# A change to a kernel

A Trainium2 kernel in raw Bass for eight cores. Each change is traced through the code before it is run; then its result is given, and at the end why.

## The inputs

From the reference program:

~~~python
kernel_name = 'mk_sandwich_d1_jaxref_4096_65b789'
def setup_inputs(seed: int = 0):
    np.random.seed(seed)
    _w = jnp.asarray
    def _L0_attn_setup():
        import jax, jax.numpy as jnp
        import numpy as np
        IN_FEATURES = 4096
        OUT_FEATURES = 4096
        WEIGHT_SPARSITY = 0.9
        key = jax.random.key(seed)
        kx, kw, km, kb = jax.random.split(key, 4)
        x = jax.random.normal(kx, (4, 2048, IN_FEATURES), dtype=jnp.float32)
        dense_w = jax.random.normal(kw, (OUT_FEATURES, IN_FEATURES), dtype=jnp.float32)
        mask = jax.random.uniform(km, (OUT_FEATURES, IN_FEATURES)) >= WEIGHT_SPARSITY
        weight = dense_w * mask.astype(jnp.float32)
        bias = jax.random.uniform(kb, (OUT_FEATURES,), dtype=jnp.float32)
        return {'x': x, 'weight': weight, 'bias': bias}
    _L0_attn_in = _L0_attn_setup()
    def _L0_ffn_setup():
        import jax, jax.numpy as jnp
        import numpy as np
        B, S, D, O, E, R = (2, 4096, 4096, 4096, 8, 16)
        TOP_K = 2
        SCALING = 32.0 / 16.0
        key = jax.random.key(seed)
        k = jax.random.split(key, 6)
        x = jax.random.normal(k[0], (B, S, D), dtype=jnp.float32)
        W_base = jax.random.normal(k[1], (O, D), dtype=jnp.float32) * 0.02
        b_base = jax.random.normal(k[2], (O,), dtype=jnp.float32) * 0.02
        W_router = jax.random.normal(k[3], (E, D), dtype=jnp.float32) * 0.01
        lora_A = jax.random.normal(k[4], (E, R, D), dtype=jnp.float32) * (1.0 / np.sqrt(D))
        lora_B = jax.random.normal(k[5], (E, O, R), dtype=jnp.float32) * 0.02
        return {'x': x, 'W_base': W_base, 'b_base': b_base, 'W_router': W_router, 'lora_A': lora_A, 'lora_B': lora_B}
    _L0_ffn_in = _L0_ffn_setup()
    _d = {
        "L0_attn_x": _L0_attn_in["x"],
        "L0_attn_weight": _L0_attn_in["weight"],
        "L0_attn_bias": _L0_attn_in["bias"],
        "L0_ffn_W_base": _L0_ffn_in["W_base"],
        "L0_ffn_b_base": _L0_ffn_in["b_base"],
        "L0_ffn_W_router": _L0_ffn_in["W_router"],
        "L0_ffn_lora_A": _L0_ffn_in["lora_A"],
        "L0_ffn_lora_B": _L0_ffn_in["lora_B"],
    }
    _x0 = _d["L0_attn_x"]
    _d["L0_attn_x"] = jax.random.normal(jax.random.fold_in(jax.random.key(seed), 1), (4, 4096, 4096), dtype=_x0.dtype)
    del _x0
    return _d
~~~

## The kernel

This version passes the check below. Parts that the changes do not touch are left out, as marked.

~~~python
import numpy as np
from contextlib import ExitStack
import concourse.bass as bass
import concourse.mybir as mybir
from concourse.bass_utils import run_bass_kernel_spmd
F32 = mybir.dt.float32
BF16 = mybir.dt.bfloat16
AF = mybir.ActivationFunctionType
ALU = mybir.AluOpType
AX = mybir.AxisListType
D = 4096
TOK = 2048
C = 512
KT = D // 128
OC = D // 128
G2 = 1024
NG = KT // 2
NCORES = 8
EPS = 1e-5
SCALING = 2.0
HPOS = 30
SKEW = 12
SCR_A = 16
SCR_F = 12
FOLD = True
HILO = True
PRE = True
HEAD = False
LAG = 2 if HEAD else 0
PA = 12
FIN_A = PA + 1
FIN_B = 2 * PA + 2
P2A = list(range(14, 22))
NW = 5
NX = 3
NZ = 2
NQ = 2
def build_steps():
    steps = []
    def stage(s, kind, order, pair, lora_pair):
        ls = 0
        for oc in order:
            if lora_pair is not None and ls == HPOS:
                steps.append((s, ls, "H", 0, lora_pair))
                ls += 1
            steps.append((s, ls, kind, oc, pair))
            ls += 1
    plain = list(range(OC))
    stage(0, "A", plain, (0, 1), None)
    stage(1, "A", plain[OC - SCR_A:] + plain[:OC - SCR_A], (2, 3), (0, 1))
    stage(2, "F", plain, (0, 1), (2, 3))
    ls = 0
    for oc in range(OC - SKEW):
        steps.append((3, ls, "F", oc, (2, 3)))
        ls += 1
    for c in (2, 3):
        for oc in range(OC - SKEW, OC):
            steps.append((3, ls, "F", oc, (c,)))
            ls += 1
    return steps
STEPS = build_steps()
NSTEP = len(STEPS)
def build_units():
    units = [[] for _ in STEPS]
    of, place, n = {}, {}, 0
    for i, (s, ls, kind, oc, chunks) in enumerate(STEPS):
        if kind == "H":
            continue
        pairs = [(c, oc) for c in chunks]
        if FOLD and i < 2:
            pairs = [(i, 0), (i, 1)]
        if FOLD and i in (2, 3):
            pairs = [(i - 2, 2), (i - 2, 3)]
        for c, o in pairs:
            k = place.get((kind, c), 0)
            place[(kind, c)] = k + 1
            units[i].append((n, c, o, k))
            of[(kind, c, k)] = n
            n += 1
    return units, of
UNITS, UNIT_OF = build_units()
POS = {(st[0], o): u[3] for st, us in zip(STEPS, UNITS) for u in us for o in (u[2],)}
UNITS_BY = [sum(len(u) for u in UNITS[:i + 1]) for i in range(NSTEP)]
H_BY = [sum(1 for st in STEPS[:i + 1] if st[2] == "H") for i in range(NSTEP)]
FIRST = 2 if FOLD else 0
BG = {0: (2, 3), 1: (0, 1), 2: (2, 3), 3: (0, 1)}
def build_nc():
    nc = bass.Bass("TRN2", target_bir_lowering=False)
    xd = nc.dram_tensor("xT", [4, 8, 128, 2048], F32, kind="ExternalInput").ap()
    wA = nc.dram_tensor("wA", [OC, 2, 128, 2048], F32, kind="ExternalInput").ap()
    wF = nc.dram_tensor("wF", [OC, 2, 128, 2176], F32, kind="ExternalInput").ap()
    aT = nc.dram_tensor("aT", [2, 128, 2176], F32, kind="ExternalInput").ap()
    bi = nc.dram_tensor("bi", [128, 64], F32, kind="ExternalInput").ap()
    idm = nc.dram_tensor("idm", [128, 128], F32, kind="ExternalInput").ap()
    outd = nc.dram_tensor("out", [4, NG, 128, G2], F32, kind="ExternalOutput").ap()
    yd = nc.dram_tensor("yd", [4, NG, 128, G2], F32, kind="Internal").ap()
    zd = nc.dram_tensor("zd", [2, 4, NG, 128, G2], BF16, kind="Internal").ap()
    wsA = nc.dram_tensor("wsA", [max(SCR_A, 1), 2, 128, 2048], BF16, kind="Internal").ap()
    wsF = nc.dram_tensor("wsF", [max(SCR_F, 1), 2, 128, 2176], BF16, kind="Internal").ap()
    with ExitStack() as _es:
        def sb(name, shape, dt):
            return _es.enter_context(nc.sbuf_tensor(name, shape, dt))
        def ps(name):
            return _es.enter_context(nc.psum_tensor(name, [128, C], F32))
        def sem(name):
            return _es.enter_context(nc.semaphore(name))
        def sems(name, n):
            return [sem(f"{name}{i}") for i in range(n)]
        U = [sb(f"U{c}_", [128, KT * C], BF16) for c in range(4)]
        W = [sb(f"w{i}_", [128, 2176], BF16) for i in range(NW)]
        zst = [[sb(f"zst{p}{i}_", [128, G2], BF16) for i in range(2)] for p in range(2)]
        sqe = [sb(f"sqe{i}_", [128, C], BF16) for i in range(4)]
        accS = [sb(f"accS{p}_", [128, C], F32) for p in range(2)]
        accQ = [sb(f"accQ{p}_", [128, C], F32) for p in range(2)]
        bgS = sb("bgS", [128, C], F32)
        bgQ = sb("bgQ", [128, C], F32)
        xr = [sb(f"xr{i}_", [128, G2], F32) for i in range(NX)]
        zr = [sb(f"zr{i}_", [128, G2], BF16) for i in range(NZ)]
        sqb = [sb(f"sqb{i}_", [128, G2], BF16) for i in range(NQ)]
# ... lines 120 to 137 left out
        P = [ps(f"P{i}_") for i in range(4)]
# ... lines 139 to 148 left out
        mm_unit = sem("mm_unit")
        z_ev = sem("z_ev")
        acc_ok = sem("acc_ok")
        z_out = [sems(f"z_out{p}_", 2) for p in range(2)]
        xr_in = sems("xr_in", NX)
        xr_out = sems("xr_out", NX)
        zr_in = sems("zr_in", NZ)
        y_ok = sem("y_ok")
        bg_a = sem("bg_a")
# ... lines 158 to 179 left out
        def col(t, k):
            return t[:, k * C:(k + 1) * C]
        def grp(t, g):
            return t[:, g * G2:(g + 1) * G2]
        def two(t):
            return t.rearrange("p (a c) -> p a c", c=C)
        def y_early(g):
            t = U[2 if g < NG // 2 else 0][:].bitcast(F32)
            return t[:, g % (NG // 2) * G2:(g % (NG // 2) + 1) * G2]
        def both(row):
            return row[:].unsqueeze(1).to_broadcast([128, 2, C])
        LN = {}
        for s, kind in ((-1, "x"), (0, "x"), (1, "z"), (1, "y"), (2, "z"), (2, "y"),
                        (3, "z")):
            pair = (0, 1) if s == -1 else BG[s]
            for c in pair:
                LN[(s, kind, c)] = len(LN)
        LN[(4, "z", 2)] = len(LN)
        LN[(4, "z", 3)] = len(LN)
        RING = {}
# ... lines 200 to 206 left out
        YN = dict(RING)
        for g in range(NG):
            YN.setdefault((4, 3, g), len(YN))
        SQ = {}
        for s, pair in ((-1, (0, 1)), (0, (2, 3)), (1, (0, 1)), (2, (2, 3))):
            for c in pair:
                for g in range(NG):
                    SQ[(s, c, g)] = len(SQ)
        def pass1(s, ls):
            a, b = BG[s]
            if 1 <= ls <= PA:
                return [(a, g) for g in range(NG * (ls - 1) // PA, NG * ls // PA)]
            if FIN_A < ls < FIN_B:
                q = ls - FIN_A
                return [(b, g) for g in range(NG * (q - 1) // PA, NG * q // PA)]
            return []
        def pass2(s, ls):
            a, b = BG[s]
            if ls in P2A:
                k = P2A.index(ls)
                return [(a, g) for g in range(NG * k // len(P2A), NG * (k + 1) // len(P2A))]
            if FIN_B <= ls < FIN_B + 4:
                return [(b, 4 * (ls - FIN_B) + g) for g in range(4)]
            return []
        END2 = OC
        def outs(ls):
            if 1 <= ls <= 8:
                return [(3, 0, 2 * (ls - 1)), (3, 0, 2 * ls - 1)]
            if 9 <= ls <= 16:
                return [(3, 1, 2 * (ls - 9)), (3, 1, 2 * ls - 17)]
            if SKEW and ls > END2:
                g = 2 * (ls - END2 - 1)
                return [(4, 2, g), (4, 2, g + 1)] if g < NG else []
            return []
        def early_in(ls):
            if END2 < ls <= END2 + NG // 2:
                return [ls - END2 - 1]
            if END2 + NG // 2 < ls:
                k = NG // 2 + 3 * (ls - END2 - NG // 2 - 1)
                return range(k, min(k + 3, NG))
            return []
        LEFT = []
        done = [r for ls in range(OC + SKEW) for r in outs(ls)]
        for c in (2, 3):
            for g in range(NG):
                if (4, c, g) not in done:
                    LEFT.append((4, c, g))
        def kept(i):
            s, ls, kind, oc, chunks = STEPS[i]
            return s == 0 and oc >= OC - SCR_A or kind == "F" and s == 2 and oc >= OC - SCR_F
        KEPT_BY = {}
        for i in range(NSTEP):
            for j in (2 * i, 2 * i + 1):
                KEPT_BY[j] = (KEPT_BY.get(j - NW, 0)) + kept(i)
        def tensor_program(t):
            def stats(s, kind, c):
                n = LN[(s, kind, c)]
                p = c % 2
                if n >= 2:
                    t.wait_ge(st_a, n - 1)
                    t.wait_ge(var_ok, n - 1)
                if HILO:
                    if kind == "y":
                        t.matmul(psM[p][:], onesf[32 * c:32 * c + 1, :],
                                 mxrow[32 * c:32 * c + 1, :], start=True, stop=True)
                    t.wait_ge(hl_ok, n - 1)
                    if kind != "y":
                        for j in range(2):
                            t.matmul(psM[p][:], onesb[:], col(sqb[0], j), start=(j == 0),
                                     stop=(j == 1))
                    for j in range(2):
                        m = t.matmul(psE[p][:], onesb[:], col(sqb[1], j), start=(j == 0),
                                     stop=(j == 1))
                    m.then_inc(st_pe, 1)
                elif kind == "y":
                    t.matmul(psM[p][:], onesf[32 * c:32 * c + 1, :], mxrow[32 * c:32 * c + 1, :],
                             start=True, stop=True)
                    t.wait_ge(bgq_ok, SQ[(s, c, NG - 1)] + 1 - 2 * NG)
                    t.matmul(psE[p][:], onesf[:], bgQ[:], start=True,
                             stop=True).then_inc(st_pe, 1)
                elif kind == "x":
                    t.wait_ge(bgq_ok, SQ[(s, c, NG - 1)] + 1 - 2 * NG)
                    t.matmul(psM[p][:], onesf[:], bgS[:], start=True, stop=True)
                    t.matmul(psE[p][:], onesf[:], bgQ[:], start=True,
                             stop=True).then_inc(st_pe, 1)
                else:
                    t.wait_ge(acc_ok, UNIT_OF[("A" if s == 1 or s == 2 and c > 1 else "F",
                                               c, OC - 1)] + 1)
                    t.matmul(psM[p][:], onesf[:], accS[p][:], start=True, stop=True)
                    t.matmul(psE[p][:], onesf[:], accQ[p][:], start=True,
                             stop=True).then_inc(st_pe, 1)
            def head_stats(c):
                p = c % 2
                for g in range(NG):
                    n = SQ[(-1, c, g)]
                    t.wait_ge(bg_a, n + 1)
                    for j in range(2):
                        k = 2 * g + j
                        t.matmul(psM[p][:], onesb[:], col(U[c], k),
                                 start=(k == 0), stop=(k == KT - 1))
                        m = t.matmul(psE[p][:], onesb[:], col(sqb[n % NQ], j),
                                     start=(k == 0), stop=(k == KT - 1))
                    m.then_inc(hd_pe, 1)
            def head_raw(c):
                p = c % 2
                for g in range(NG + LAG):
                    if g < NG:
                        if g % 2 == 0:
                            t.wait_ge(ux_in[c][g // 2], 16)
                        for k in (2 * g, 2 * g + 1):
                            for o in range(2):
# ... lines 318 to 325 left out
                                if k == KT - 1:
                                    m.then_inc(mm_unit, 1)
                    if g >= LAG:
                        n = SQ[(-1, c, g - LAG)]
                        t.wait_ge(bg_a, n + 1)
                        if HEAD and c == 0 and g - LAG == NG - 1:
                            t.wait_ge(hs_ok, 1)
                            t.matmul(psM[p][:], onesf[:], bgS[:], start=True, stop=True)
                        for j in range(2):
                            k = 2 * (g - LAG) + j
                            if not (HEAD and c == 0):
                                t.matmul(psM[p][:], onesb[:], col(U[c], k),
                                         start=(k == 0), stop=(k == KT - 1))
# ... lines 339 to 346 left out
                                             W[2 * o + k // 16][:, k % 16 * 128:
                                                                (k % 16 + 1) * 128],
                                             onesb[:, 0:1], start=(k == 0), stop=(k == KT - 1))
                        m.then_inc(ws_pe, 1)
            def half(i, kh, chunk_no):
                s, ls, kind, oc, chunks = STEPS[i]
                j = 2 * i + kh
                c = chunks[chunk_no]
                wt = W[j % NW]
                if kind == "H":
                    bank = psE[c % 2]
                else:
                    n = UNIT_OF[(kind, c, POS[(s, oc)])]
                    bank = P[n % 4]
                    if kh == 0 and n >= 4:
                        t.wait_ge(z_ev, n - 3)
                if chunk_no == 0 or i == FIRST:
                    t.wait_ge(w_in[j % NW], 16 * (j // NW + 1))
                for q in range(16):
                    k = 16 * kh + q
                    if i == FIRST and k % 2 == 0:
                        t.wait_ge(u_ok, NG * c + k // 2 + 1)
                    m = t.matmul(bank[:], wt[:, q * 128:(q + 1) * 128], col(U[c], k),
                                 start=(k == 0), stop=(k == KT - 1 and kind != "F"))
                last = chunk_no == len(chunks) - 1
                if kind == "H":
                    return
                if kh == 0:
                    if last:
                        m.then_inc(w_half, 1)
                elif kind == "A":
                    m.then_inc(mm_unit, 1)
                elif kind == "F":
                    t.matmul(bank[:], wt[:, 2048:2176], hp[c][:], start=False,
                             stop=True).then_inc(mm_unit, 1)
            def gated(c):
                for ii in (2, 3):
                    t.wait_ge(z_ev, UNIT_OF[("A", c, ii)] - 3)
                for kh in range(2):
                    for q in range(16):
                        k = 16 * kh + q
                        if k % 2 == 0:
                            t.wait_ge(u_ok, NG * c + k // 2 + 1)
                        for ii in (2, 3):
                            m = t.matmul(P[UNIT_OF[("A", c, ii)] % 4][:],
                                         W[(2 * ii + kh) % NW][:, q * 128:(q + 1) * 128],
                                         col(U[c], k), start=(k == 0), stop=(k == KT - 1))
                            if k == 15:
                                m.then_inc(w_half, 1)
                            if k == KT - 1:
                                m.then_inc(mm_unit, 1)
            def logits(i, c, last):
                for tt in range(4):
                    e = (c % 2) * 32 + tt * 8
                    for k in range(KT):
                        m = t.matmul(psM[0][:, e:e + 8],
                                     U[c][:, k * C + tt * 128:k * C + (tt + 1) * 128],
                                     W[(2 * i + k // 16) % NW][:, 2048 + k % 16 * 8:
                                                               2056 + k % 16 * 8],
                                     start=(k == 0), stop=(k == KT - 1))
                if last:
                    m.then_inc(h_mm, 1)
            def spread_weights(c, nth, tgt, last):
                for tt in range(4):
                    j = (c % 2) * 4 + tt
                    m = t.matmul(tgt[:, tt * 128:(tt + 1) * 128],
                                 sqb[0][:, j * 128:(j + 1) * 128], ident[:],
                                 start=True, stop=True)
                if last:
                    m.then_inc(wer_pe, 1)
# ... lines 417 to 420 left out
                head_raw(1)
            else:
                head_stats(0)
            for i in range(FIRST, NSTEP):
                s, ls, kind, oc, chunks = STEPS[i]
                if i == FIRST and not FOLD:
                    half(i, 0, 0)
                    half(i, 1, 0)
                    head_stats(1)
                    half(i, 0, 1)
                    half(i, 1, 1)
                    continue
                if FOLD and i in (2, 3):
                    if i == 2:
                        for ii in (2, 3):
                            half(ii, 0, 0)
                            half(ii, 1, 0)
                        gated(1)
                    continue
                if ls == 0 and s in (1, 2, 3):
                    if s == 1:
                        t.wait_ge(u_ok, 4 * NG)
                    else:
                        t.wait_ge(hp_ok, 2 * (s - 1))
                if kind == "H":
# ... lines 446 to 448 left out
                for kh in range(2):
                    for no in range(len(chunks)):
                        half(i, kh, no)
                    if kh == 0 and s < 3:
                        if ls == FIN_A:
                            stats(s, "x" if s == 0 else "y", BG[s][0])
                        if ls == FIN_B:
                            stats(s, "x" if s == 0 else "y", BG[s][1])
                    if kh == 0 and ls == 0 and s in (1, 2, 3):
                        stats(s, "z", BG[s][0])
                if ls == 0 and s in (1, 2, 3):
                    stats(s, "z", BG[s][1])
                if kind == "H":
                    logits(i, chunks[0], False)
                    logits(i, chunks[1], True)
                if s in (1, 2) and ls == HPOS + 1:
                    t.wait_ge(wx_ok, s)
                    spread_weights(BG[s][0], s, psM[1], False)
                    spread_weights(BG[s][1], s, psM[0], True)
                if SKEW and s == 3 and ls == END2:
                    stats(4, "z", 2)
            if not SKEW:
                stats(4, "z", 2)
            stats(4, "z", 3)
        def vector_program(v):
            count = [0]
            def held(inst):
                count[0] += 1
                inst.then_inc(v_self, 1)
            def settle():
                v.wait_ge(v_self, count[0])
            def accumulate(tgt, src, first):
                if first:
                    held(v.tensor_copy(tgt, src))
                else:
                    held(v.tensor_add(tgt, tgt, src))
            def unit_sums(n, c, oc, k, stage):
                p = c % 2
                z = col(U[c - 2], oc) if stage == 3 else col(zst[p][(k // 2) % 2], k % 2)
                v.wait_ge(z_ev, n + 1)
                settle()
                accumulate(accS[p][:], z, k == 0)
                if k == 0:
                    v.tensor_copy(accQ[p][:], sqe[n % 4][:]).then_inc(acc_ok, 1)
                else:
                    if n > 0:
                        v.wait_ge(acc_ok, n)
                    v.tensor_add(accQ[p][:], accQ[p][:], sqe[n % 4][:]).then_inc(acc_ok, 1)
            def split(s, kind, c):
                if not HILO:
                    return
                n = LN[(s, kind, c)]
                if n >= 3:
                    v.wait_ge(st_pe, n - 2)
                settle()
                sums = [(1, bgQ)] if kind == "y" else [(0, bgS), (1, bgQ)]
                if kind == "z":
                    sums = [(0, accS[c % 2]), (1, accQ[c % 2])]
                    v.wait_ge(acc_ok, UNIT_OF[("A" if s == 1 or s == 2 and c > 1 else "F",
                                               c, OC - 1)] + 1)
                else:
                    v.wait_ge(bgq_ok, SQ[(s, c, NG - 1)] + 1 - 2 * NG)
                for k, acc in sums:
                    held(v.tensor_copy(col(sqb[k], 0), acc[:]))
                settle()
                for k, acc in sums:
                    m = v.tensor_sub(col(sqb[k], 1), acc[:], col(sqb[k], 0))
                    if k == 1:
                        m.then_inc(hl_ok, 1)
                    else:
                        held(m)
            def variance(s, kind, c):
                n = LN[(s, kind, c)]
                v.wait_ge(st_a, n + 1)
                v.tensor_sub(var[:], psE[c % 2][:], var[:]).then_inc(var_ok, 1)
            def ring_y(s, c, g, from_ring):
                zt = zr[ZR[(s, c, g)] % NZ][:] if from_ring else grp(U[c - 2], g)
                if from_ring:
                    v.wait_ge(zr_in[ZR[(s, c, g)] % NZ], 16 * (ZR[(s, c, g)] // NZ + 1))
                held(v.tensor_sub(two(zt), two(zt), both(mb[c % 2])))
                settle()
                held(v.tensor_mul(two(zt), two(zt), both(ib[c % 2])))
                settle()
                if (s, c, g) in RING:
                    r = RING[(s, c, g)]
                    v.wait_ge(xr_in[r % NX], 16 * (r // NX + 1))
                    yt = xr[r % NX][:]
                else:
                    v.wait_ge(yp_in[g], 16)
                    yt = y_early(g)
                v.tensor_add(yt, yt, zt).then_inc(y_ok, 1)
            def square_sums(s, c, g, with_sum):
                n = SQ[(s, c, g)]
                v.wait_ge(bg_a, n + 1)
                for j in range(2):
                    settle()
# ... lines 545 to 553 left out
            def unfold(n, c, o):
                v.wait_ge(mm_unit, n + 1)
                v.wait_ge(ws_a, 1)
                held(v.scalar_tensor_tensor(P[n][:], mb[c][:], wsn[:, o:o + 1], P[n][:],
                                            ALU.mult, ALU.add))
                settle()
                v.tensor_mul(P[n][:], P[n][:], ib[c][:]).then_inc(fix_ok, 1)
            def normalise(c, g):
                held(v.tensor_sub(two(grp(U[c], g)), two(grp(U[c], g)), both(mb[c % 2])))
                settle()
                v.tensor_mul(two(grp(U[c], g)), two(grp(U[c], g)),
                             both(ib[c % 2])).then_inc(u_ok, 1)
            def route(s):
                def e8(t):
                    return t[:].rearrange("p (a e) -> p a e", e=8)
                def spread(t):
                    return t[:].unsqueeze(2).to_broadcast([128, 8, 8])
# ... lines 571 to 616 left out
            for i in range(NSTEP):
                s, ls, kind, oc, chunks = STEPS[i]
                if s in (1, 2, 3) and ls == 1:
                    variance(s, "z", BG[s][0])
                    variance(s, "z", BG[s][1])
                if i > 0:
                    for n, c, o, k in UNITS[i - 1]:
                        unit_sums(n, c, o, k, STEPS[i - 1][0])
                if s in (1, 2, 3) and ls == 0:
                    split(s, "z", BG[s][0])
                    split(s, "z", BG[s][1])
                if s < 3:
                    groups = pass1(s, ls)
                    for c, g in groups:
                        if s > 0:
                            if g == 0:
                                v.wait_ge(ib_ok, LN[(s, "z", c)] + 1)
                            ring_y(s, c, g, True)
                        if g > 0:
                            square_sums(s, c, g - 1, s == 0)
                    if groups and groups[-1][1] == NG - 1:
                        square_sums(s, groups[-1][0], NG - 1, s == 0)
                        split(s, "x" if s == 0 else "y", groups[-1][0])
                    kind2 = "x" if s == 0 else "y"
                    if ls == FIN_A:
                        variance(s, kind2, BG[s][0])
                        v.wait_ge(ib_ok, LN[(s, kind2, BG[s][0])] + 1)
                    if ls == FIN_B:
                        variance(s, kind2, BG[s][1])
                        v.wait_ge(ib_ok, LN[(s, kind2, BG[s][1])] + 1)
                    for c, g in pass2(s, ls):
                        normalise(c, g)
                    if s > 0 and ls == HPOS + 1:
                        route(s)
                    if s > 0 and ls == HPOS + 2:
                        for c in BG[s]:
                            v.wait_ge(wer_a, 2 * (s - 1) + c % 2 + 1)
                            v.tensor_mul(hp[c][:], psE[c % 2][:], hp[c][:]).then_inc(hp_ok, 1)
                else:
                    if SKEW and ls == END2:
                        split(4, "z", 2)
                    if SKEW and ls == END2 + 1:
                        variance(4, "z", 2)
                        v.wait_ge(ib_ok, LN[(4, "z", 2)] + 1)
                    for ss, c, g in outs(ls):
                        if g == 0 and ss == 3:
                            v.wait_ge(ib_ok, LN[(3, "z", c)] + 1)
                        ring_y(ss, c, g, ss == 3)
            for n, c, o, k in UNITS[NSTEP - 1]:
                unit_sums(n, c, o, k, 3)
            if not SKEW:
                split(4, "z", 2)
            split(4, "z", 3)
            for ss, c, g in LEFT:
                if g == 0:
                    variance(4, "z", c)
                    v.wait_ge(ib_ok, LN[(4, "z", c)] + 1)
                ring_y(ss, c, g, False)
        def scalar_program(a):
            def inverse(s, kind, c):
                n = LN[(s, kind, c)]
                p = c % 2
                if s == -1:
                    a.wait_ge(hd_pe, NG * (c + 1))
                else:
                    a.wait_ge(st_pe, n - 1)
                if n >= 1:
                    a.wait_ge(ib_ok, n)
                if kind == "x":
                    a.activation(mxrow[32 * c:32 * c + 1, :], psM[p][32 * c:32 * c + 1, :],
                                 AF.Copy, scale=float(D))
                if kind != "x" or s >= 0:
                    settle_bg(s, kind, c)
                a.copy(mb[p][:], psM[p][:])
                a.activation(var[:], psM[p][:], AF.Square).then_inc(st_a, 1)
                a.wait_ge(var_ok, n + 1)
                a.activation(var[:], var[:], AF.Ln, bias=epst[:]).then_inc(ln_ok, 1)
                a.wait_ge(ln_ok, n + 1)
                a.activation(ib[p][:], var[:], AF.Exp, scale=-0.5).then_inc(ib_ok, 1)
            def settle_bg(s, kind, c):
                if kind == "z":
                    if s < 4:
                        a.wait_ge(u_ok, 2 * NG * (s + 1))
                    else:
                        a.wait_ge(y_ok, 6 * NG)
                elif kind == "y":
                    a.wait_ge(y_ok, RING[(s, c, NG - 1)] + 1)
                else:
                    a.wait_ge(u_ok, 2 * NG)
            def evacuate(i):
                s = STEPS[i][0]
                kind = STEPS[i][2]
                for n, c, oc, k in UNITS[i]:
                    p = c % 2
                    if FOLD and i < 2:
                        a.wait_ge(fix_ok, n + 1)
                    else:
                        a.wait_ge(mm_unit, n + 1)
                    if n >= 4:
                        a.wait_ge(acc_ok, n - 3)
                    if s < 3:
                        pair = s * NG + k // 2
                        if k % 2 == 0 and pair >= 2:
                            a.wait_ge(z_out[p][pair % 2], 16 * (pair // 2))
                        z = col(zst[p][pair % 2], k % 2)
                    else:
                        z = col(U[c - 2], oc)
                    b = bis[:, (0 if kind == "A" else 32) + oc:
                            (0 if kind == "A" else 32) + oc + 1]
                    a.activation(z, P[n % 4][:], AF.Identity, bias=b)
                    a.activation(sqe[n % 4][:], P[n % 4][:], AF.Square,
                                 bias=b).then_inc(z_ev, 1)
            def square(s, c, g, src):
                n = SQ[(s, c, g)]
                if n >= NQ:
                    if s == -1:
                        a.wait_ge(hd_pe, n - NQ + 1)
                    elif n - NQ >= 2 * NG:
                        a.wait_ge(bgq_ok, n - NQ + 1 - 2 * NG)
                    else:
                        a.wait_ge(hd_pe, n - NQ + 1)
                a.activation(sqb[n % NQ][:], src, AF.Square).then_inc(bg_a, 1)
            a.wait_ge(b_in, 16)
            a.wait_ge(c_v, 3)
            for c in (0, 1):
                for g in range(NG):
# ... lines 743 to 749 left out
                    if FOLD and c == 1 and g == 10:
                        evacuate(0)
                inverse(-1, "x", c)
            if FOLD:
                evacuate(1)
            for i in range(NSTEP):
                s, ls, kind, oc, chunks = STEPS[i]
                if s in (1, 2, 3) and ls == 1:
                    inverse(s, "z", BG[s][0])
                    inverse(s, "z", BG[s][1])
                if s < 3:
                    for c, g in pass1(s, ls):
                        if s == 0:
                            if g % 2 == 0:
                                a.wait_ge(ux_in[c][g // 2], 16)
                            square(s, c, g, grp(U[c], g))
                        else:
                            r = RING[(s, c, g)]
                            a.wait_ge(y_ok, r + 1)
                            a.copy(grp(U[c], g), xr[r % NX][:])
                            square(s, c, g, xr[r % NX][:])
                    kind2 = "x" if s == 0 else "y"
                    if ls == FIN_A:
                        inverse(s, kind2, BG[s][0])
                    if ls == FIN_B:
                        inverse(s, kind2, BG[s][1])
                    if s > 0 and ls == HPOS + 1:
                        a.wait_ge(rt_v, 2 * s)
                        a.activation(e2[:], e2[:], AF.Exp).then_inc(rt_a, 1)
                        a.activation(el[:], el[:], AF.Exp).then_inc(rt_a, 1)
                    if s > 0 and ls == HPOS + 2:
                        a.wait_ge(wer_pe, s)
                        a.copy(hp[BG[s][0]][:], psM[1][:]).then_inc(wer_a, 1)
                        a.copy(hp[BG[s][1]][:], psM[0][:]).then_inc(wer_a, 1)
                elif SKEW and ls == END2 + 1:
                    inverse(4, "z", 2)
                if i >= FIRST:
                    evacuate(i)
            if not SKEW:
                inverse(4, "z", 2)
            inverse(4, "z", 3)
        def gpsimd_program(g):
            def weights(i, halves=(0, 1)):
                s, ls, kind, oc, chunks = STEPS[i]
                for kh in halves:
                    j = 2 * i + kh
                    o = j - NW
                    if o >= 0 and kept(o // 2):
                        g.wait_ge(w_kept[o % NW], 16 * KEPT_BY[o])
                    if o >= 0:
                        if STEPS[o // 2][2] == "H":
                            g.wait_ge(h_mm, H_BY[o // 2])
                        elif o % 2 == 0:
                            g.wait_ge(w_half, o // 2 + 1 - H_BY[o // 2])
                        elif FOLD and o in (1, 5):
                            g.wait_ge(mm_unit, o + 2)
                        else:
                            g.wait_ge(mm_unit, UNITS_BY[o // 2])
                    if kind == "H":
                        g.dma_start(W[j % NW][:], aT[kh]).then_inc(w_in[j % NW], 16)
                    elif s == 1 and oc >= OC - SCR_A:
                        g.dma_start(W[j % NW][:, 0:2048],
                                    wsA[oc - OC + SCR_A, kh]).then_inc(w_in[j % NW], 16)
                    elif s == 3 and oc >= OC - SCR_F:
                        g.dma_start(W[j % NW][:],
                                    wsF[oc - OC + SCR_F, kh]).then_inc(w_in[j % NW], 16)
                    elif kind == "A":
                        g.dma_start(W[j % NW][:, 0:2048],
                                    wA[oc, kh]).then_inc(w_in[j % NW], 16)
                    else:
                        g.dma_start(W[j % NW][:], wF[oc, kh]).then_inc(w_in[j % NW], 16)
            def x_load(c, b):
                g.dma_start(U[c][:, b * 2048:(b + 1) * 2048],
                            xd[c, b]).then_inc(ux_in[c][b], 16)
            for b in range(8):
                x_load(0, b)
                if b == 0:
                    g.dma_start(ident[:], idm).then_inc(id_in, 16)
                if FOLD and b in (0, 2):
                    weights(0, (b // 2,))
                    weights(1, (b // 2,))
            if not FOLD:
                weights(0)
            for b in range(8):
                x_load(1, b)
            first = max(FIRST, 1)
            for i in range(first, NSTEP):
                weights(i)
                if i < first + 16:
                    x_load(2 + (i - first) // 8, (i - first) % 8)
        def sync_program(y):
            def spill(i):
                s = STEPS[i][0]
                if s == 3:
                    return
                for n, c, oc, k in UNITS[i]:
                    if k % 2 == 1:
                        p = c % 2
                        pair = s * NG + k // 2
                        y.wait_ge(z_ev, n + 1)
                        y.dma_start(zd[s // 2, c, oc // 2],
                                    zst[p][pair % 2][:]).then_inc(z_out[p][pair % 2], 16)
            def keep(i):
                if i >= NSTEP or not kept(i):
                    return
                s, ls, kind, oc, chunks = STEPS[i]
                for kh in range(2):
                    j = 2 * i + kh
                    y.wait_ge(w_in[j % NW], 16 * (j // NW + 1))
                    if kind == "A":
                        y.dma_start(wsA[oc - OC + SCR_A, kh],
                                    W[j % NW][:, 0:2048]).then_inc(w_kept[j % NW], 16)
                    else:
                        y.dma_start(wsF[oc - OC + SCR_F, kh],
                                    W[j % NW][:]).then_inc(w_kept[j % NW], 16)
            def load(s, c, g):
                r = RING[(s, c, g)]
                if r >= NX:
                    y.wait_ge(xr_out[r % NX], 16 * (r // NX))
                src = xd[c, g // 2, :, (g % 2) * G2:(g % 2 + 1) * G2] if s < 3 else yd[c, g]
                y.dma_start(xr[r % NX][:], src).then_inc(xr_in[r % NX], 16)
                if s < 4:
                    z = ZR[(s, c, g)]
                    if z >= NZ:
                        y.wait_ge(y_ok, z - NZ + 1)
                    y.dma_start(zr[z % NZ][:],
                                zd[0 if s < 3 else 1, c, g]).then_inc(zr_in[z % NZ], 16)
            def early(g):
                if g < NG // 2:
                    y.wait_ge(mm_unit, UNIT_OF[("F", 2, OC - 1)] + 1)
                else:
                    y.wait_ge(y_ok, YN[(4, 2, NG - 1)] + 1)
                y.dma_start(y_early(g), yd[3, g]).then_inc(yp_in[g], 16)
            def store(s, c, g):
                y.wait_ge(y_ok, YN[(s, c, g)] + 1)
                if (s, c, g) not in RING:
                    y.dma_start(outd[c, g], y_early(g)).then_inc(o_out, 16)
                    return
                r = RING[(s, c, g)]
                if s < 3:
                    y.wait_ge(bg_a, SQ[(s, c, g)] + 1)
                tgt = yd[c, g] if s < 3 else outd[c, g]
                y.dma_start(tgt, xr[r % NX][:]).then_inc(xr_out[r % NX], 16)
            def ahead(s, c, g):
                if (s, c, g) not in RING:
                    return
                r = RING[(s, c, g)] + NX - 1
                if r < len(RING):
                    s2, c2, g2 = RING_AT[r]
                    if s2 == s or (s, s2) == (3, 4):
                        load(s2, c2, g2)
            y.dma_start(bis[:], bi).then_inc(b_in, 16)
            for i in range(NSTEP):
                s, ls, kind, oc, chunks = STEPS[i]
                if i > 0:
                    spill(i - 1)
                if s in (1, 2, 3) and ls == 0:
                    for p in range(2):
                        for k in range(2):
                            y.wait_ge(z_out[p][k], 16 * (NG // 2) * s)
                    if s == 3:
                        for k in range(NX):
                            y.wait_ge(xr_out[k], 16 * len(range(k, 4 * NG, NX)))
                    for g in range(NX - 1):
                        load(s, BG[s][0], g)
                if s in (1, 2):
                    for c, g in pass1(s, ls):
                        store(s, c, g)
                        ahead(s, c, g)
                elif s == 3:
                    for ss, c, g in outs(ls):
                        store(ss, c, g)
# ... lines 922 to 926 left out
            for ss, c, g in LEFT:
                if PRE and (c, g) == (3, 0):
                    for k in range(NG):
                        if all(k not in early_in(ls) for ls in range(OC + SKEW)):
                            early(k)
                store(ss, c, g)
                ahead(ss, c, g)
            if PRE:
                y.wait_ge(o_out, 16 * NG)
            for k in range(NX):
                y.wait_ge(xr_out[k], 16 * len(range(k, len(RING), NX)))
        ZR = {}
        RING_AT = list(RING)
# ... lines 940 to 949 left out
_NC_CACHE = None
def kernel(L0_attn_x, L0_attn_weight, L0_attn_bias, L0_ffn_W_base, L0_ffn_b_base,
# ... lines 952 to 954 left out
    W = np.asarray(L0_attn_weight, dtype=np.float32)
# ... lines 956 to 961 left out
    B, S, _ = x.shape
    T = B * S
    def tile_w(Wm):
        return Wm.reshape(OC, 128, 2, 16, 128).transpose(0, 2, 4, 3, 1).reshape(OC, 2, 128, 2048)
# ... lines 966 to 975 left out
    if _NC_CACHE is None:
        _NC_CACHE = build_nc()
# ... lines 978 to 981 left out
    for core in range(NCORES):
# ... lines 983 to 991 left out
~~~

## The check

Each version is built for the chip and then run in the instruction-level simulator with its race detector on. The run must end, and the outputs must be finite and agree with the reference within bounds. A version can fail by a data race, a semaphore race, a deadlock, NaN or inf, wrong values, a read of memory that it has not written, or a refusal by the build. The simulator fills memory that was never written with NaN and refuses most reads of bytes that still belong to an earlier tile.

## Change 1, to the kernel above

~~~diff
--- before.py
+++ after.py
@@ -23,9 +23,11 @@
 SCR_A = 16
 SCR_F = 12
 FOLD = True
+COPY_AT = (0, 6, 12, 13, 14, 15)
 HILO = True
+ASTORE = False
 PRE = True
-HEAD = False
+HEAD = True
 LAG = 2 if HEAD else 0
 PA = 12
 FIN_A = PA + 1
@@ -48,18 +50,23 @@
     plain = list(range(OC))
     stage(0, "A", plain, (0, 1), None)
     stage(1, "A", plain[OC - SCR_A:] + plain[:OC - SCR_A], (2, 3), (0, 1))
-    stage(2, "F", plain, (0, 1), (2, 3))
+    rest = iter(plain[:OC - SCR_F])
+    copied = iter(plain[OC - SCR_F:])
+    stage(2, "F", [next(copied if k // 2 in COPY_AT else rest) for k in plain],
+          (0, 1), (2, 3))
     ls = 0
     for oc in range(OC - SKEW):
         steps.append((3, ls, "F", oc, (2, 3)))
         ls += 1
-    for c in (2, 3):
-        for oc in range(OC - SKEW, OC):
-            steps.append((3, ls, "F", oc, (c,)))
+    for chunks, ocs in (((2,), range(OC - SKEW, OC - 2)), ((2, 3), (OC - 2, OC - 1)),
+                        ((3,), range(OC - SKEW, OC - 2))):
+        for oc in ocs:
+            steps.append((3, ls, "F", oc, chunks))
             ls += 1
     return steps
 STEPS = build_steps()
 NSTEP = len(STEPS)
+JOINT = NSTEP - (SKEW - 2) - 2
 def build_units():
     units = [[] for _ in STEPS]
     of, place, n = {}, {}, 0
@@ -71,6 +78,8 @@
             pairs = [(i, 0), (i, 1)]
         if FOLD and i in (2, 3):
             pairs = [(i - 2, 2), (i - 2, 3)]
+        if i in (JOINT, JOINT + 1):
+            pairs = [(2 + i - JOINT, OC - 2), (2 + i - JOINT, OC - 1)]
         for c, o in pairs:
             k = place.get((kind, c), 0)
             place[(kind, c)] = k + 1
@@ -228,22 +237,23 @@
             if FIN_B <= ls < FIN_B + 4:
                 return [(b, 4 * (ls - FIN_B) + g) for g in range(4)]
             return []
-        END2 = OC
+        END2 = STEPS[JOINT + 1][1]
         def outs(ls):
             if 1 <= ls <= 8:
                 return [(3, 0, 2 * (ls - 1)), (3, 0, 2 * ls - 1)]
             if 9 <= ls <= 16:
                 return [(3, 1, 2 * (ls - 9)), (3, 1, 2 * ls - 17)]
-            if SKEW and ls > END2:
-                g = 2 * (ls - END2 - 1)
+            if ls >= END2:
+                g = 2 * (ls - END2)
                 return [(4, 2, g), (4, 2, g + 1)] if g < NG else []
             return []
         def early_in(ls):
-            if END2 < ls <= END2 + NG // 2:
-                return [ls - END2 - 1]
-            if END2 + NG // 2 < ls:
-                k = NG // 2 + 3 * (ls - END2 - NG // 2 - 1)
-                return range(k, min(k + 3, NG))
+            if END2 + 5 <= ls <= END2 + 8:
+                k = 2 * (ls - END2 - 5)
+                return [k, k + 1]
+            if END2 + 8 < ls:
+                k = NG // 2 + 4 * (ls - END2 - 9)
+                return range(k, min(k + 4, NG))
             return []
         LEFT = []
         done = [r for ls in range(OC + SKEW) for r in outs(ls)]
@@ -430,6 +440,15 @@
                     half(i, 0, 1)
                     half(i, 1, 1)
                     continue
+                if i == JOINT:
+                    for no in range(2):
+                        for ii in (JOINT, JOINT + 1):
+                            half(ii, 0, no)
+                            half(ii, 1, no)
+                            if (no, ii) == (1, JOINT):
+                                stats(4, "z", 2)
+                if i in (JOINT, JOINT + 1):
+                    continue
                 if FOLD and i in (2, 3):
                     if i == 2:
                         for ii in (2, 3):
@@ -465,10 +484,6 @@
                     t.wait_ge(wx_ok, s)
                     spread_weights(BG[s][0], s, psM[1], False)
                     spread_weights(BG[s][1], s, psM[0], True)
-                if SKEW and s == 3 and ls == END2:
-                    stats(4, "z", 2)
-            if not SKEW:
-                stats(4, "z", 2)
             stats(4, "z", 3)
         def vector_program(v):
             count = [0]
@@ -653,9 +668,8 @@
                             v.wait_ge(wer_a, 2 * (s - 1) + c % 2 + 1)
                             v.tensor_mul(hp[c][:], psE[c % 2][:], hp[c][:]).then_inc(hp_ok, 1)
                 else:
-                    if SKEW and ls == END2:
+                    if ls == END2:
                         split(4, "z", 2)
-                    if SKEW and ls == END2 + 1:
                         variance(4, "z", 2)
                         v.wait_ge(ib_ok, LN[(4, "z", 2)] + 1)
                     for ss, c, g in outs(ls):
@@ -664,8 +678,6 @@
                         ring_y(ss, c, g, ss == 3)
             for n, c, o, k in UNITS[NSTEP - 1]:
                 unit_sums(n, c, o, k, 3)
-            if not SKEW:
-                split(4, "z", 2)
             split(4, "z", 3)
             for ss, c, g in LEFT:
                 if g == 0:
@@ -726,6 +738,10 @@
                     a.activation(z, P[n % 4][:], AF.Identity, bias=b)
                     a.activation(sqe[n % 4][:], P[n % 4][:], AF.Square,
                                  bias=b).then_inc(z_ev, 1)
+                    if ASTORE and s < 3 and k % 2 == 1:
+                        a.wait_ge(z_ev, n + 1)
+                        a.dma_start(zd[s // 2, c, oc // 2],
+                                    zst[p][pair % 2][:]).then_inc(z_out[p][pair % 2], 16)
             def square(s, c, g, src):
                 n = SQ[(s, c, g)]
                 if n >= NQ:
@@ -768,6 +784,9 @@
                             a.wait_ge(y_ok, r + 1)
                             a.copy(grp(U[c], g), xr[r % NX][:])
                             square(s, c, g, xr[r % NX][:])
+                            if ASTORE:
+                                a.wait_ge(bg_a, SQ[(s, c, g)] + 1)
+                                a.dma_start(yd[c, g], xr[r % NX][:]).then_inc(xr_out[r % NX], 16)
                     kind2 = "x" if s == 0 else "y"
                     if ls == FIN_A:
                         inverse(s, kind2, BG[s][0])
@@ -781,12 +800,10 @@
                         a.wait_ge(wer_pe, s)
                         a.copy(hp[BG[s][0]][:], psM[1][:]).then_inc(wer_a, 1)
                         a.copy(hp[BG[s][1]][:], psM[0][:]).then_inc(wer_a, 1)
-                elif SKEW and ls == END2 + 1:
+                elif s == 3 and ls == END2:
                     inverse(4, "z", 2)
                 if i >= FIRST:
                     evacuate(i)
-            if not SKEW:
-                inverse(4, "z", 2)
             inverse(4, "z", 3)
         def gpsimd_program(g):
             def weights(i, halves=(0, 1)):
@@ -803,6 +820,8 @@
                             g.wait_ge(w_half, o // 2 + 1 - H_BY[o // 2])
                         elif FOLD and o in (1, 5):
                             g.wait_ge(mm_unit, o + 2)
+                        elif o == 2 * JOINT + 1:
+                            g.wait_ge(mm_unit, UNITS_BY[JOINT] + 1)
                         else:
                             g.wait_ge(mm_unit, UNITS_BY[o // 2])
                     if kind == "H":
@@ -840,7 +859,7 @@
         def sync_program(y):
             def spill(i):
                 s = STEPS[i][0]
-                if s == 3:
+                if s == 3 or ASTORE:
                     return
                 for n, c, oc, k in UNITS[i]:
                     if k % 2 == 1:
@@ -881,6 +900,8 @@
                     y.wait_ge(y_ok, YN[(4, 2, NG - 1)] + 1)
                 y.dma_start(y_early(g), yd[3, g]).then_inc(yp_in[g], 16)
             def store(s, c, g):
+                if ASTORE and s < 3:
+                    return
                 y.wait_ge(y_ok, YN[(s, c, g)] + 1)
                 if (s, c, g) not in RING:
                     y.dma_start(outd[c, g], y_early(g)).then_inc(o_out, 16)
~~~

### Trace

1. The hunks, in order.
- Constants: `COPY_AT` and `ASTORE = False` are new, and `HEAD = True` makes `LAG` 2.
- `build_steps`: the stage 2 order is mixed, the stage 3 tail is reordered, and `JOINT` is defined.
- `build_units`: the units of the two joint steps are regrouped by chunk.
- `END2`, `outs`, `early_in`: the y schedule is shifted.
- PE: a joint block replaces two steps, and `stats(4, "z", 2)` moves inside it.
- DVE and ACT: `split`, `variance` and `inverse` for (4, z, 2) all sit at `END2`, and the `not SKEW` branches go.
- ACT stores under `ASTORE`, with matching early returns on sync.
- gpsimd: a special wait for `o == 2 * JOINT + 1`.

2. Numbers. Stage 0 has 32 steps, stages 1 and 2 have 33 each, and stage 3 has 20 + 10 + 2 + 10 = 42, so `NSTEP` = 140. `JOINT` = 140 - 10 - 2 = 128, which is stage 3 ls 30. `END2` = `STEPS[129][1]` = 31. Kind A takes units 0..127, stage 2 takes 128..191, and stage 3 ls 0..19 takes 192..231. Steps ls 20..29 (chunk 2, oc 20..29) take 232..241. `JOINT` takes 242, 243 for (2,30), (2,31). `JOINT+1` takes 244, 245 for (3,30), (3,31). The last ten steps take 246..255.

3. Stage 2 order: do pairs stay pairs? `k // 2 in COPY_AT` selects positions 0, 1, 12, 13 and 24..31, so 12 from `copied` and 20 from `rest`. Both iterators begin on an even oc and are consumed two at a time, so `zd[s // 2, c, oc // 2]` at odd k still names the right pair. Both chunks take the same k for one oc, so `POS` for stage 2 is single-valued. Slot reuse after a kept step waits on `w_kept` with `KEPT_BY`, which is computed from the steps. This closes.

4. Is `POS` still single-valued in stage 3? The line is `POS = {(st[0], o): u[3] ...}`; its key lacks the chunk, and a later unit overwrites an earlier one. For chunk 2, k equals oc throughout. For chunk 3, oc 0..19 have k = oc, then `JOINT+1` gives oc 30 k = 20 and oc 31 k = 21, then oc 20..29 get k = 22..31. Chunk 3 units come last, so `POS[(3,20)]` = 22, ..., `POS[(3,29)]` = 31, `POS[(3,30)]` = 20, `POS[(3,31)]` = 21. These are right for chunk 3 and wrong for chunk 2.

5. Effect on PE. `half` uses `n = UNIT_OF[(kind, c, POS[(s, oc)])]`, `bank = P[n % 4]`, `t.wait_ge(z_ev, n - 3)`. At ls 20, chunk 2, oc 20: n = `UNIT_OF[("F",2,22)]` = 234, bank 2. `evacuate` for that step uses the unit's own n = 232: it waits `mm_unit` 233 and reads `P[0]`. Bank 0 still holds unit 228. So oc 20 of chunk 2 receives an older product.

6. First trips, for ordering. ls 20 writes bank 2 after `z_ev >= 231`, which covers unit 230, the previous reader of bank 2. ls 22 has n = 236, bank 0, after `z_ev >= 233`, which covers the read for unit 232. ls 28 has n = 242, bank 2, `z_ev >= 239`. ls 29 has n = 243, bank 3, `z_ev >= 240`. These waits can be met, since ACT may be up to the count PE has signalled. There is no conflict up to here, only data shifted by two units.

7. The joint steps. For `half(128, 0, 0)`: chunk 2, oc 30, `POS` 20, n = 232, bank 0, with `t.wait_ge(z_ev, 229)`, long met. The strongest earlier PE wait on `z_ev` is 240, taken at ls 29, which covers ACT through unit 239. Unit 240 is evacuated after `mm_unit` 241, signalled at the end of ls 28, and its two activations read `P[240 % 4]` = bank 0. Does anything else order those reads before PE's writes to bank 0? PE's `w_in` wait comes from gpsimd loads, gated by `w_half` and `mm_unit`, which PE itself raises. `hl_ok` is waited only in the later `stats`. Nothing orders them: a PE write and an ACT read of the same bank are unordered.

8. The next one is alike: `half(129, 0, 0)` has n = 233, bank 1, waits `z_ev >= 230`; unit 241 is read by ACT from bank 1 after `mm_unit` 242, at the end of ls 29. It is also unordered. The Trainium skill's PSUM page says that two engines on one bank and quadrant at once collide and that the hardware does not arbitrate, so no implicit protection exists. PE's queue order does not help, because the other party is ACT.

9. Could a hang precede this? Up to ls 30 the PE waits are all reachable. In the joint block, chunk 3 takes n = 244 (`z_ev >= 241`) and n = 245 (`z_ev >= 242`), both reachable. `stats(4, "z", 2)` needs `hl_ok`, from DVE's `split` at ls 31 after units 242 and 243; these need `mm_unit` 244, signalled by chunk 2's two halves beforehand. ACT's `inverse` sits before `evacuate(129)`, so there is no cycle. The `y_ok` demand of 6·16 = 96 is met by ls 16.

10. Weight slots. `o == 2 * JOINT + 1` waits `UNITS_BY[128] + 1` = 245, signalled by `half(128, 1, 1)`, the last reader of that slot. The five slots hold the four joint halves. Closed.

11. Early y. `early` for g < 8 writes `U[2]` after `mm_unit` 244, and chunk 2's PE reads finish by then; mm_unit counts completions, so the wrong bank does not matter here. The upper groups wait on `y_ok` for (4, 2, 15). Closed. `ASTORE` is False, so its added DMAs are never issued.

12. `HEAD`. PE takes `hs_ok`, then multiplies by `bgS`; the producer of `hs_ok` and of that sum lies in left-out lines. No fault can be shown there. With `LAG` 2, PE consumes group g-2 after `bg_a`, and ACT reuses `sqb` after `hd_pe`; this agrees with `NQ` = 2.

13. Weighing. The `POS` overwrite is certain. It gives chunk 2 wrong columns from oc 20 on, but that shows only when outputs are compared. During the run, the joint block writes banks 0 and 1 with stale `z_ev` thresholds (229 and 230), against ACT's unordered reads for units 240 and 241. A race detector should report this before any comparison. The forecast is a data race on PSUM, with wrong values as the alternative.

Verdict before the run: it fails with a data race (chance of passing: 4 in 100).

### Result

The version failed with a data race.

~~~text
PsumBankConflict: PSUM bank conflict (core 0): PE WRITE(P0_) and the earlier Activation READ(P0_) both use PSUM bank 0, partitions 0-31, and nothing orders them: the earlier instruction is Activation instruction #743 and engine PE is only synchronized with Activation instructions through #741.
Prior Instruction I-14976 : ACT Activation out=[dt.bfloat16@sqe0__set:[[512, 128], [1, 512]]] in=[dt.float32@P0__set:[[512, 128], [1, 512]], dt.float32@bis_set+60:[[64, 128], [1, 1]], 1, 0] func=ActivationFunctionType.Square  update:S[z_ev]++1
Current Instruction I-9392 :  PE Matmult out=[dt.float32@P0__set:[[512, 128], [1, 512]]] in=[dt.bfloat16@U2__set:[[16384, 128], [1, 512]], dt.bfloat16@w1__set:[[2176, 128], [1, 128]]] start_tensor_calc=True stop_tensor_calc=False tile_size=(128, 128) tile_position=(0, 0) 
~~~

## Trying a fix

Steps 4, 5 and 7 found it: I-9392 is PE's write to P0_ from U2 and w1 (half 256), I-14976 ACT's read for unit 240 (bis column 60, oc 28). A key with the chunk gives each half its own unit, mending bank and z_ev threshold together.

~~~diff
--- before.py
+++ after.py
@@ -89,5 +89,5 @@
     return units, of
 UNITS, UNIT_OF = build_units()
-POS = {(st[0], o): u[3] for st, us in zip(STEPS, UNITS) for u in us for o in (u[2],)}
+POS = {(st[0], u[1], u[2]): u[3] for st, us in zip(STEPS, UNITS) for u in us}
 UNITS_BY = [sum(len(u) for u in UNITS[:i + 1]) for i in range(NSTEP)]
 H_BY = [sum(1 for st in STEPS[:i + 1] if st[2] == "H") for i in range(NSTEP)]
@@ -367,5 +367,5 @@
                     bank = psE[c % 2]
                 else:
-                    n = UNIT_OF[(kind, c, POS[(s, oc)])]
+                    n = UNIT_OF[(kind, c, POS[(s, c, oc)])]
                     bank = P[n % 4]
                     if kh == 0 and n >= 4:
~~~

PE now takes units 242 to 245 in the joint block, with z_ev thresholds 239 to 242, each covering the last reader of its bank. Chunk 2 from oc 20 on lands where evacuate reads it. The remaining risks are a left-out line that still uses the old key, and a fault in the HEAD path or the sync schedule, whose lines are partly left out. The printed counts close, so a pass is likely. Chance of passing: 84 in 100.

The patched version passed the check.

The run confirms the chunk in the key, for bank and threshold together, and the left-out lines work with the new key. It is a cure: PE's thresholds 239 to 242 each cover the last reader of the bank written, with no wait added and no part of the change given up. The patched version was not run on a chip. The printed code shows no other place that needs the same mend.

## Why change 1 failed

The rule that decides the case is the check's, and the Trainium skill's PSUM page agrees: TensorE and ScalarE must not use one bank and quadrant at once, and the hardware does not arbitrate. Something must order PE's write to a bank after ACT's earlier reads of it; for the banks of `P` in this kernel that is a `z_ev` count which covers the last read.

In the earlier kernel both chunks took oc in one order, so one k per stage and oc was right for both, and the shared key was harmless.

A chip risks the same collision, and chunk 2's products from oc 20 on would also land in banks that `evacuate` does not read for them.

The trace in hindsight. The forecast of a data race was right, by the right cause. Step 4 found the key collision and step 7 decided it; both hold.

Step 12 rests partly on left-out lines. The patched version keeps `HEAD = True` and passes, so that doubt is settled as far as the check reaches. The pass also agrees with steps 9 to 11 on hangs, weight slots and early loads.

The wrong values of steps 5 and 6, which the race report came before, had the same key as their cause. The patched version passes the comparison of outputs as well.

To carry over. When a change gives chunks different processing orders, check that every table keyed by stage and oc still has one value per key. Then recompute the bank and semaphore threshold that the producer derives from it against those the consumer uses.
